# A change to a kernel

A Trainium2 kernel in raw Bass. Each change is traced through the code before it is run; then its result is given, and at the end why.

## The inputs

The reference program's inputs, by name, type and shape:

~~~text
x: float32 [4, 384, 48, 48]
L0_conv_conv_w: float32 [384, 1, 7, 7]
L0_conv_bn_gamma: float32 [384]
L0_conv_bn_beta: float32 [384]
L0_conv_bn_mean: float32 [384]
L0_conv_bn_var: float32 [384]
L0_conv_ln_gamma: float32 [384]
L0_conv_ln_beta: float32 [384]
L0_conv_qkv_w: float32 [1152, 384]
L0_conv_qkv_b: float32 [1152]
L0_conv_proj_w: float32 [384, 384]
L0_conv_proj_b: float32 [384]
L1_conv_dw_w: float32 [384, 1, 7, 7]
L1_conv_dw_b: float32 [384]
L1_conv_ln_g: float32 [384]
L1_conv_ln_b: float32 [384]
L1_conv_w1: float32 [384, 1536]
L1_conv_b1: float32 [1536]
L1_conv_grn_g: float32 [1536]
L1_conv_grn_b: float32 [1536]
L1_conv_w2: float32 [1536, 384]
L1_conv_b2: float32 [384]
~~~

## The kernel

This version passes the check below. Parts that the changes do not touch are left out, as marked.

~~~python
from contextlib import ExitStack
from itertools import product
import numpy as np
import concourse.bass as bass
from concourse import mybir
from concourse.alu_op_type import AluOpType as ALU
F32 = mybir.dt.float32
F32R = mybir.dt.float32r
ACT = mybir.ActivationFunctionType
AX = mybir.AxisListType
B, C, H, W = 4, 384, 48, 48
N = H * W
P = 128
CT = C // P
HEADS, HD = 8, 48
CHUNK = 384
NCH = N // CHUNK
FH = 4 * C
FT = FH // P
PR, PW = 8, 4
PS = PR * PW
PC = P // PS
PG = C // PC
RB, WB = H // PR, W // PW
RUN = RB * WB
TALL = (RB + 1) * WB
TAPS = 6 * PS
KS = 7
LATE = KS // 2
HALF_S = PS // 2
# ... lines 31 to 34 left out
def f32(ap):
    return ap.bitcast(F32)
# ... lines 37 to 51 left out
def half_pieces(n):
    return ((HALF_S, PS, WB),) if n % 2 else ((0, EARLY_S, 0), (EARLY_S, HALF_S, WB))
def at_least(eng, sem, count):
    if not isinstance(count, int) or count > 0:
        eng.wait_ge(sem, count)
class SplitWeights:
    PIECE = 1152
    def __init__(self, nc, held, staged, tag, *sources):
# ... lines 60 to 63 left out
        self.raw = [staged.enter_context(nc.sbuf_tensor(f"{tag}_raw{n}", [P, w], F32)) for n, w in enumerate(widths)]
# ... lines 65 to 68 left out
    def load(self, sp):
        for raw, src in zip(self.raw, self.sources):
            sp.dma_start(raw[:], src).then_inc(self.arrived, 16)
    def round(self, act, i):
        n, cut = self.cuts[i]
        if i == 0:
            act.wait_ge(self.arrived, 16 * len(self.sources))
        act.activation(self.hi[n][:, cut], self.raw[n][:, cut], ACT.Copy).then_inc(self.rounded, 1)
    def low(self, dve, i):
        n, cut = self.cuts[i]
        dve.wait_ge(self.rounded, i + 1)
        dve.tensor_tensor(self.lo[n][:, cut], self.raw[n][:, cut], f32(self.hi[n][:, cut]), ALU.subtract).then_inc(self.ready, 1)
def conv_stage(nc, tag, src, taps, affine, dst, beside, nb=B):
    BESIDE_AT = {8 * (i + 1): i for i in range(len(beside.cuts))}
    assert max(BESIDE_AT) < PG
    with ExitStack() as ctx:
        def sb(name, shape, dt=F32):
            return ctx.enter_context(nc.sbuf_tensor(f"{tag}_{name}", shape, dt))
        def psum(name, shape):
# ... lines 88 to 94 stand in the diff
        x_hi = sb("x_hi", [P, 3, WB + 2, RB + 2, nb], F32R)
        x_lo = sb("x_lo", [P, 3, WB + 2, RB + 2, nb], F32R)
        par = sb("par", [P, affine.shape[1], PG])
        scale, shift = sb("scale", [P, PG]), sb("shift", [P, PG])
        tmp = sb("tmp", [P, 3, PG])
        eps_bn = sb("eps_bn", [P, 1])
        res = sb("res", [P, 3, nb, RB + 1, WB])
        acc = psum("acc", [P, 3, 512])
        x_in = [sem(f"x_in{k}") for k in range(3)]
        tap_in = [sem(f"tap_in{k}") for k in range(3)]
        stored = [sem(f"stored{k}") for k in range(3)]
        par_in, zeroed, bn_sd, bn_dve = sem("par_in"), sem("zeroed"), sem("bn_sd"), sem("bn_dve")
        raw_zeroed = sem("raw_zeroed")
        x_hi_made, x_lo_made = sem("x_hi_made"), sem("x_lo_made")
        band_hi_made, band_lo_made = sem("band_hi_made"), sem("band_lo_made")
        conv_done, res_made = sem("conv_done"), sem("res_made")
        src_v = (src.rearrange("(g c) s b n -> g (c s) b n", c=PC) if len(src.shape) == 4 else
                 src.rearrange("b (g c) (s n) -> g (c s) b n", c=PC, s=PS))
        dst_v = dst.rearrange("(g c) s b n -> g (c s) (b n)", c=PC)
# ... lines 114 to 118 left out
        def inner(t, k):
            return t[:, k, 1:WB + 1, 1:RB + 1, :]
        def within(g):
            return g < PG
        def uses(g, k):
            return (g - k) // 3
        block = ctx.enter_context(nc.Block())
        @block.sync
        def _(sp):
            def load(g):
                k, use = g % 3, g // 3
                at_least(sp, x_lo_made, g - 2)
                sp.dma_start(x_raw[:, k].rearrange("p b r w -> p b (r w)"), src_v[g]).then_inc(x_in[k], 16)
                at_least(sp, band_lo_made, g - 2)
                if g < 3:
# ... lines 134 to 140 stand in the diff
            load(2)
            beside.load(sp)
            for g in range(3, PG):
                load(g)
            for k in range(3):
                sp.wait_ge(stored[k], PG // 3 * 16)
        @block.scalar
        def _(act):
# ... lines 149 to 155 stand in the diff
                act.activation(res[:, k].rearrange("p b r w -> p w r b"), acc[:, k, 0:nb * (RB + 1) * WB].rearrange(
                    "p (w r b) -> p w r b", r=RB + 1, b=nb), ACT.Identity,
                               scale=scale[:, bass.ds(g, 1)], bias=shift[:, bass.ds(g, 1)]).then_inc(res_made, 1)
            def store(g, k):
                act.wait_ge(res_made, g + 1)
                act.dma_start(dst_v[g], res[:, k].rearrange("p b r w -> p (b r w)")).then_inc(stored[k], 16)
            def body(g, k):
                if within(g + 1):
                    band(g + 1, (k + 1) % 3)
                if not isinstance(g, int) or g >= 2:
                    store(g - 2, (k + 1) % 3)
                act.wait_ge(x_in[k], uses(g, k) * 16 + 16)
                at_least(act, conv_done, g - 2)
                act.activation(inner(x_hi, k), x_raw[:, k].rearrange("p b r w -> p w r b"), ACT.Copy).then_inc(x_hi_made, 1)
                if g >= 1:
                    finish(g - 1, (k + 2) % 3)
                if g in BESIDE_AT:
                    beside.round(act, BESIDE_AT[g])
            band(0, 0)
            act.wait_ge(par_in, 16)
            act.wait_ge(zeroed, 2)
            if batch_norm:
                act.activation(tmp[:, 0], par[:, 3], ACT.Sqrt, bias=eps_bn[:, 0:1]).then_inc(bn_sd, 1)
            act.wait_ge(bn_dve, steps_bn)
            groups(act, body)
            finish(PG - 1, (PG - 1) % 3)
            for g in (PG - 2, PG - 1):
                store(g, g % 3)
        @block.vector
        def _(dve):
# ... lines 186 to 192 stand in the diff
                dve.tensor_tensor(inner(x_lo, k), x_raw[:, k].rearrange("p b r w -> p w r b"), f32(inner(x_hi, k)),
                                  ALU.subtract).then_inc(x_lo_made, 1)
                if within(g + 1):
                    band(g + 1, (k + 1) % 3)
                if g - 1 in BESIDE_AT:
                    beside.low(dve, BESIDE_AT[g - 1])
            dve.memset(eps_bn[:], 1e-5)
            dve.memset(f32(x_hi[:]), 0.0).then_inc(zeroed, 1)
            dve.memset(f32(x_lo[:]), 0.0).then_inc(zeroed, 1)
            dve.wait_ge(par_in, 16)
            if batch_norm:
                dve.wait_ge(bn_sd, 1)
                dve.reciprocal(tmp[:, 1], tmp[:, 0]).then_inc(bn_dve, 1)
                dve.wait_ge(bn_dve, 1)
                dve.tensor_tensor(scale[:], par[:, 0], tmp[:, 1], ALU.mult).then_inc(bn_dve, 1)
# ... lines 208 to 210 left out
                dve.tensor_tensor(shift[:], par[:, 1], tmp[:, 2], ALU.subtract).then_inc(bn_dve, 1)
# ... lines 212 to 218 left out
        def _(pool):
            for k in range(3):
                pool.memset(band_raw[:, k], 0.0).then_inc(raw_zeroed, 1)
                pool.wait_ge(raw_zeroed, k + 1)
        @block.tensor
        def _(pe):
            def body(g, k):
                pe.wait_ge(band_hi_made, g + 1)
                pe.wait_ge(x_lo_made, g + 1)
                at_least(pe, res_made, g - 2)
                for j, (mat, x) in enumerate(((band_hi, x_hi), (band_hi, x_lo), (band_lo, x_hi))):
                    if j == 2:
                        pe.wait_ge(band_lo_made, g + 1)
                    for o in range(2):
                        for e in range(3):
                            last = pe.matmul(acc[:, k, 0:nb * (RB + 1) * WB],
# ... lines 235 to 239 left out
def qkv_stage(nc, ident, x, local, ln_g, ln_b, w, qb, kb, q_outs, k_outs, v_out, nb=B):
    S = nb * NCH
    NT = CHUNK // P
    OUTS = NT + 2 * CT
    with ExitStack() as ctx:
        def sb(name, shape, dt=F32):
            return ctx.enter_context(nc.sbuf_tensor(f"n_{name}", shape, dt))
        def psum(name, shape):
            return ctx.enter_context(nc.psum_tensor(f"n_{name}", shape, F32))
        def sem(name):
            return ctx.enter_context(nc.semaphore(f"n_{name}"))
# ... lines 251 to 261 left out
        full = sb("full", [P, 2, CT, CHUNK])
# ... lines 263 to 280 left out
        normed, full_made, hi_made, lo_made = sem("normed"), sem("full_made"), sem("hi_made"), sem("lo_made")
# ... lines 282 to 300 left out
        def _(sp):
# ... lines 302 to 316 left out
            for it in range(S + 3):
# ... lines 318 to 321 left out
                if it % 3 == 1 and it // 3 + 1 < 2 * nb:
# ... lines 323 to 340 left out
        def _(dve):
# ... lines 342 to 357 left out
            def normal(which, j, t):
                dve.tensor_scalar(nrm[:, which, j % 2, t], ps_tok[:, t, 0:C], mv[:, t, 0:1], rstd[:, t:t + 1],
                                  ALU.subtract, ALU.mult).then_inc(normed, 1)
            def v_low(s, j, t):
# ... lines 362 to 364 left out
                dve.tensor_tensor(f32r(v[:, j % 2, t, :, 1, :]), slot(j, t).rearrange("p (h d) -> p h d", d=HD),
                                  v[:, j % 2, t, :, 0, :], ALU.subtract).then_inc(out_taken, 1)
            def k_low(s, j, t):
# ... lines 368 to 370 left out
                dve.scalar_tensor_tensor(out=k_lo[:, j % 2, t], in0=slot(j, NT + t), scalar=qk_bias[:, 1, t:t + 1],
                                         in1=f32(k_hi[:, j % 2, t]), op0=ALU.add, op1=ALU.subtract).then_inc(out_taken, 1)
# ... lines 373 to 411 left out
        def _(act):
# ... lines 413 to 421 left out
            def v_high(s, j, t):
# ... lines 423 to 425 left out
                act.activation(f32r(v[:, j % 2, t, :, 0, :]), slot(j, t).rearrange("p (h d) -> p h d", d=HD),
                               ACT.Copy).then_inc(v_hi_made, 1)
# ... lines 428 to 432 left out
            def high(n, m, t):
                act.wait_ge(full_made, n * CT + t + 1)
                act.activation(hi[:, m, t], full[:, m, t], ACT.Copy).then_inc(hi_made, 1)
            def body(it, j):
# ... lines 437 to 446 left out
                if turns:
                    at_least(act, lo_made, (n - 1) * CT)
                    at_least(act, out_done, (n - 1) * OUTS)
                    for t in range(CT):
                        affine(full[:, m, t], n * 2, t).then_inc(full_made, 1)
# ... lines 452 to 468 left out
                if ends:
                    at_least(act, q_stored, (s - 1) * 32)
                    for t in range(CT):
                        act.wait_ge(out_taken, s * OUTS + NT + CT + t + 1)
                        act.activation(q_hi[:, k, t], q_full[:, k, t], ACT.Copy).then_inc(q_hi_made, 1)
            chunks(act, body)
        @block.gpsimd
        def _(pool):
            def body(it, j):
                s, n = it - 2, it - 1
                k, m = j % 2, (j + 1) % 2
                if earlier(it, 1):
                    at_least(pool, out_done, (n - 1) * OUTS)
                    for t in range(CT):
                        pool.wait_ge(hi_made, n * CT + t + 1)
                        pool.tensor_tensor(lo[:, m, t], full[:, m, t], f32(hi[:, m, t]), ALU.subtract).then_inc(lo_made, 1)
                if earlier(it, 2):
                    at_least(pool, q_stored, (s - 1) * 32)
                    for t in range(CT):
                        pool.wait_ge(q_hi_made, s * CT + t + 1)
                        pool.tensor_tensor(q_lo[:, k, t], q_full[:, k, t], f32(q_hi[:, k, t]), ALU.subtract).then_inc(q_lo_made, 1)
            chunks(pool, body)
        @block.tensor
        def _(pe):
# ... lines 493 to 523 left out
            def body(it, j):
# ... lines 525 to 543 left out
                if earlier(it, 1):
                    pe.wait_ge(full_made, n * CT + CT)
# ... lines 546 to 549 left out
def attend_stage(nc, ident, q_in, k_in, v_in, out, nb=B):
    NHEAD = nb * HEADS
    KT = N // P
    PAIRS = KT // 2
    STEPS = NCH * PAIRS
    LAG = 4
# ... lines 556 to 559 left out
    assert UNITS == STEPS and (2 * STEPS) % SLOTS == 0
# ... lines 561 to 569 left out
    AHEAD = STEPS - MAX_FROM
    assert (NHEAD - 2) % TURN == 0 and TURN % 2 == 0
    HALF = STEPS // 2
    COMB_AT = {PAIRS * c + PAIRS - 1 + LAG + 2: c for c in range(NCH)}
    LO_DVE = [n for n in range(STEPS) if n % 2 == 1]
    ON_DVE = {n: i for i, n in enumerate(LO_DVE)}
    ON_POOL = {n: i for i, n in enumerate(n for n in range(STEPS) if n not in ON_DVE)}
    with ExitStack() as ctx:
        def sb(name, shape, dt=F32):
            return ctx.enter_context(nc.sbuf_tensor(f"a_{name}", shape, dt))
        def psum(name, shape):
            return ctx.enter_context(nc.psum_tensor(f"a_{name}", shape, F32))
        def sem(name):
            return ctx.enter_context(nc.semaphore(f"a_{name}"))
# ... lines 584 to 621 left out
        def slot(par, n):
            return (par * STEPS + n) % SLOTS
        def back(h, n, d):
            return (h, n - d) if n >= d else (h - 1, n - d + STEPS)
        def bodies(body, eng):
            body(-1, 1, main=False, prev=False, nxt=True)
            body(0, 0, main=True, prev=False, nxt=True)
            with eng.Fori(0, (NHEAD - 2) // TURN) as i:
                for j in range(1, TURN + 1):
                    body(i * TURN + j, j % 2, main=True, prev=True, nxt=True)
            body(NHEAD - 1, 1, main=True, prev=True, nxt=False)
            body(NHEAD, 0, main=False, prev=True, nxt=False)
# ... lines 634 to 637 left out
        def max_unit(h, par, n, main, nxt):
            if n >= MAX_FROM and nxt:
                return h + 1, 1 - par, n - MAX_FROM
            if n < MAX_FROM and main:
                return h, par, n + STEPS - MAX_FROM
# ... lines 643 to 645 left out
        def _(sp):
            def load(g):
                b, h = g // HEADS, g % HEADS
                sp.wait_ge(q_k_hi_in, g * 64)
                at_least(sp, s_done, (g - 1) * STEPS)
# ... lines 651 to 661 left out
                at_least(sp, o_done, (g - 1) * STEPS)
# ... lines 663 to 691 left out
        def _(pool):
# ... lines 693 to 703 left out
            def body(h, par, main, prev, nxt):
                for n in range(STEPS):
                    if main and n in ON_POOL:
                        pool.wait_ge(e_hi_made, h * STEPS + n + 1)
                        at_least(pool, o_done, h * STEPS + n - SLOTS + 1)
                        e = slot(par, n)
                        pool.tensor_tensor(e_lo[:, e], e_full[:, e], f32(e_hi[:, e]), ALU.subtract).then_inc(lo_pool, 1)
            bodies(body, pool)
        @block.scalar
        def _(act):
            def hi_of(h, par, n):
                act.wait_ge(e_made, h * STEPS + n + 1)
                at_least(act, o_done, h * STEPS + n - SLOTS + 1)
                act.activation(e_hi[:, slot(par, n)], e_full[:, slot(par, n)], ACT.Copy).then_inc(e_hi_made, 1)
            def take_out(h, c):
                act.wait_ge(o_done, h * STEPS + PAIRS * (c + 1))
                at_least(act, comb_done, h * NCH + c - 1)
                act.activation(o_t[:, c % 2], ps_o[0:ROW + 1, 0:CHUNK], ACT.Copy).then_inc(o_out, 1)
            def row_of_maxima(h, par, half):
                act.wait_ge(row_turned, h * 2 + half + 1)
                at_least(act, row_in[half], h * 16)
                act.activation(f32r(mx_row[:, half]), ps_x[0:HQ, 0:P], ACT.Copy, scale=-1.0).then_inc(row_out, 1)
# ... lines 726 to 730 left out
            def body(h, par, main, prev, nxt):
                for n in range(STEPS):
                    c, r = divmod(n - LAG - 1, PAIRS)
                    if main and n >= LAG + PAIRS and r == PAIRS - 1:
                        take_out(h, c)
                    if prev and n == LAG:
                        take_out(h - 1, NCH - 1)
                    if main:
                        act.wait_ge(s_done, h * STEPS + n + 1)
                        p_h, p_n = back(h, n, SLOTS)
                        if prev or n >= SLOTS:
# ... lines 742 to 746 left out
                    if n == 0 and prev:
                        hi_of(h - 1, 1 - par, STEPS - 1)
                    if nxt and n == FOLD_0_AT + TURN_LAG:
                        row_of_maxima(h + 1, 1 - par, 0)
                    if main and n == FOLD_1_AT + TURN_LAG:
# ... lines 752 to 754 left out
        def _(dve):
# ... lines 756 to 760 left out
            def lo_of(h, par, n):
                dve.wait_ge(e_hi_made, h * STEPS + n + 1)
                at_least(dve, o_done, h * STEPS + n - SLOTS + 1)
                e = slot(par, n)
                dve.tensor_tensor(e_lo[:, e], e_full[:, e], f32(e_hi[:, e]), ALU.subtract).then_inc(lo_dve, 1)
# ... lines 766 to 787 left out
            def body(h, par, main, prev, nxt):
                for n in range(STEPS):
                    unit = max_unit(h, par, n, main, nxt)
                    if unit is not None:
                        maxima(*unit)
                    if prev and n < 2 and n - 2 + STEPS in ON_DVE:
                        lo_of(h - 1, 1 - par, n - 2 + STEPS)
                    if main and n >= 2 and n - 2 in ON_DVE:
                        lo_of(h, par, n - 2)
                    if main and n in COMB_AT:
                        normalise(h, COMB_AT[n])
                    if prev and n + STEPS in COMB_AT:
                        normalise(h - 1, COMB_AT[n + STEPS])
                    if nxt and n == FOLD_0_AT:
                        fold(h + 1, 1 - par, 0)
                    if main and n == FOLD_1_AT:
# ... lines 804 to 806 left out
        def _(pe):
# ... lines 808 to 827 left out
            def scores(h, par, n):
# ... lines 829 to 834 left out
                at_least(pe, e_made, h * STEPS + n - 1)
# ... lines 836 to 844 left out
            def products(h, par, n):
                c, r = divmod(n, PAIRS)
                if n == 0:
                    pe.wait_ge(v_in_sem, (h + 1) * 16)
                if r == 0:
                    at_least(pe, o_out, h * NCH + c)
                pe.wait_ge(e_hi_made, h * STEPS + n + 1)
                wait_lo(pe, h, n)
                for j, part in enumerate((e_hi, e_lo)):
                    for t in range(2):
                        last = pe.matmul(ps_o[0:ROW + 1, 0:CHUNK], v[:, par, 2 * r + t, 0:ROW + 1], part[:, slot(par, n), t],
                                         start=r == 0 and j == 0 and t == 0, stop=r == PAIRS - 1 and j == 1 and t == 1)
                last.then_inc(o_done, 1)
            def combine(h, c):
                take_ps_x(o_made, h * NCH + c + 1)
                pe.wait_ge(o_out, h * NCH + c + 1)
                for t in range(3):
                    last = pe.matmul(ps_x[:, t * (HD + 1):(t + 1) * (HD + 1)], o_t[:, c % 2, t * P:(t + 1) * P],
                                     comb[:], start=True, stop=True)
                last.then_inc(comb_done, 1)
            def turn(h, par, half):
                take_ps_x(row_out, h * 2 + half + 1)
                pe.wait_ge(mx_fin, h * 2 + half + 1)
                pe.transpose(ps_x[0:HQ, 0:P], mx[:, par, half * HQ:(half + 1) * HQ], ident[:]).then_inc(row_turned, 1)
            def body(h, par, main, prev, nxt):
# ... lines 870 to 875 stand in the diff
                    if unit is not None:
                        maxima(*unit)
                    if main and n in COMB_AT:
                        combine(h, COMB_AT[n])
                    if prev and n + STEPS in COMB_AT:
                        combine(h - 1, COMB_AT[n + STEPS])
                    if nxt and n == FOLD_0_AT + TURN_LAG:
# ... lines 883 to 892 stand in the diff
    T3 = CHUNK // P
    with ExitStack() as ctx:
        def sb(name, shape, dt=F32):
            return ctx.enter_context(nc.sbuf_tensor(f"p_{name}", shape, dt))
        def psum(name, shape):
            return ctx.enter_context(nc.psum_tensor(f"p_{name}", shape, F32))
        def sem(name):
            return ctx.enter_context(nc.semaphore(f"p_{name}"))
        w_hi, w_lo = (part[2][:].rearrange("p (t n) -> p t n", t=CT) for part in (w.hi, w.lo))
        vb = sb("vb", [P, CT])
        pb = sb("pb", [P, CT])
        o_tok = sb("o_tok", [P, 2, T3, C])
        res = sb("res", [P, 3, CT, CHUNK])
        o_hi = sb("o_hi", [P, 2, CT, CHUNK], F32R)
# ... lines 907 to 911 left out
        hi_made, lo_made, y_done, y_made, stored = (sem("hi_made"), sem("lo_made"), sem("y_done"), sem("y_made"),
# ... lines 913 to 918 left out
        def _(sp):
            sp.dma_start(vb[:], v_bias.rearrange("(t p) -> p t", p=P), allow_slow_non_contiguous=True).then_inc(par_in, 16)
            sp.dma_start(pb[:], p_bias.rearrange("(t p) -> p t", p=P), allow_slow_non_contiguous=True).then_inc(par_in, 16)
            for it in range(S + 2):
                if it < S:
# ... lines 924 to 927 left out
                    at_least(sp, y_made, (it - 2) * CT)
                    sp.dma_start(res[:, it % 3], x_v[it // NCH, :, :, (it % NCH) * CHUNK:(it % NCH + 1) * CHUNK]).then_inc(res_in, 16)
                if it >= 2:
                    s = it - 2
                    at_least(sp, stored, s * 16)
                    sp.wait_ge(y_made, s * CT + CT)
# ... lines 934 to 945 left out
        def _(dve):
            dve.wait_ge(par_in, 32)
            for it in range(S + 1):
                if it < S:
                    for t in range(CT):
                        dve.wait_ge(hi_made, it * CT + t + 1)
                        dve.scalar_tensor_tensor(out=o_lo[:, it % 2, t], in0=ps_t[:, t, 0:CHUNK], scalar=vb[:, t:t + 1],
                                                 in1=f32(o_hi[:, it % 2, t]), op0=ALU.add,
                                                 op1=ALU.subtract).then_inc(lo_made, 1)
                if it >= 1:
# ... lines 956 to 958 left out
                    for t in range(CT):
                        dve.wait_ge(y_done, s * CT + t + 1)
                        dve.scalar_tensor_tensor(out=yt[:, s % 2, t], in0=ps_y[:, t, 0:CHUNK], scalar=pb[:, t:t + 1],
                                                 in1=res[:, s % 3, t], op0=ALU.add, op1=ALU.add).then_inc(y_made, 1)
        @block.tensor
        def _(pe):
# ... lines 965 to 972 left out
            def mul(s, k):
                pe.wait_ge(lo_made, (s + 1) * CT)
                for m in range(CT):
                    at_least(pe, y_made, (s - 1) * CT + m + 1)
# ... lines 977 to 986 left out
def mlp_stage(nc, ident, ones, src, ln_g, ln_b, w, b1, grn_g, grn_b, b2, y, out, nb=B):
    with ExitStack() as ctx:
        def sb(name, shape, dt=F32):
            return ctx.enter_context(nc.sbuf_tensor(f"m_{name}", shape, dt))
        def psum(name, shape):
            return ctx.enter_context(nc.psum_tensor(f"m_{name}", shape, F32))
        def sem(name):
            return ctx.enter_context(nc.semaphore(f"m_{name}"))
        NF = NCH * FT
        NC3 = NCH * CT
        w1_hi, w1_lo = (part[0][:].rearrange("p (t n) -> p t n", t=CT) for part in (w.hi, w.lo))
        w2_hi, w2_lo = (part[1][:].rearrange("p (t n) -> p t n", t=FT) for part in (w.hi, w.lo))
        hid = sb("hid", [P, FT, N])
        io = sb("io", [P, CT, CHUNK])
        full = sb("full", [P, CT, CHUNK])
        x_hi, x_lo = sb("x_hi", [P, CT, CHUNK], F32R), sb("x_lo", [P, CT, CHUNK], F32R)
        h_hi, h_lo = sb("h_hi", [P, 2, CHUNK], F32R), sb("h_lo", [P, 2, CHUNK], F32R)
        junk = sb("junk", [P, CHUNK])
        par = sb("par", [P, 3, FT])
        bias2, gam, bet = sb("bias2", [P, CT]), sb("gam", [P, CT]), sb("bet", [P, CT])
        sq = sb("sq", [P, FT, NCH])
        tot, gx, nx, gn, scale = (sb(n, [P, FT]) for n in ("tot", "gx", "nx", "gn", "scale"))
        mean = sb("mean", [P, 3])
        NT = CHUNK // P
        st, mv, sd, rstd, eps = sb("st", [P, NT, 6]), sb("mv", [P, NT, 2]), sb("sd", [P, NT]), sb("rstd", [P, NT]), sb("eps", [P, 1])
        ps_h, ps_y, ps_ln = psum("ps_h", [P, 3, 512]), psum("ps_y", [P, CT, 512]), psum("ps_ln", [P, 2, 512])
        ps_sum = ps_ln[:, 1, 0:FT]
# ... lines 1014 to 1020 stand in the diff
        h_used, y_done, y_made, stored = sem("h_used"), sem("y_done"), sem("y_made"), sem("stored")
        USES = FT - 1
        TOK_AT, SD_AT, NORMAL_AT = 2, 2, 3
        CH_AT = {7: 0, 8: 1, 9: 2}
        X_AT = {2: 0, 3: 1, 4: 2}
        NEXT_LN, NEXT_X = 3, 4
        NEXT_STATS, NEXT_SD, NEXT_NORMAL = {2: 0, 3: 1, 4: 2}, 5, {6: 0, 7: 1, 8: 2}
        NEXT_CH = {9: 0, 10: 1, 11: 2}
        def slot_used(eng, b, n):
            c, f = divmod(n - 2, FT)
            if n < 2:
                at_least(eng, y_done, b * NC3)
            elif f == FT - 1:
                eng.wait_ge(y_done, (b * NCH + c + 1) * CT)
# ... lines 1035 to 1037 left out
        def pieces(c):
            found, at = [], c * CHUNK
            while at < (c + 1) * CHUNK:
                s, r = divmod(at, RUN)
                shift = 0 if s < EARLY_S else WB
                if r or (s + 1) * RUN > (c + 1) * CHUNK:
                    upto = min((s + 1) * RUN, (c + 1) * CHUNK)
                    found.append((at - c * CHUNK, s, s + 1, shift + r, shift + r + upto - at))
                else:
                    last = min((c + 1) * CHUNK // RUN, EARLY_S if s < EARLY_S else PS)
                    upto = last * RUN
                    found.append((at - c * CHUNK, s, last, shift, shift + RUN))
                at = upto
            return found
        PIECES = [len(pieces(c)) * CT * 16 for c in range(NCH)]
        def landed(u):
# ... lines 1054 to 1062 stand in the diff
            at = max(u % NCH, 1) * CHUNK
            return hid[:, CT:2 * CT, at:at + CHUNK]
        block = ctx.enter_context(nc.Block())
        @block.sync
        def _(sp):
            def raw(u):
# ... lines 1069 to 1075 stand in the diff
                        sp.dma_start(raw_of(u)[:, t, at:at + (s1 - s0) * (n1 - n0)].rearrange("p (s n) -> p s n", n=n1 - n0),
                                     src[t * P:(t + 1) * P, s0:s1, b, n0:n1]).then_inc(raw_in, 16)
            def results(b):
                for c in range(NCH):
                    if c == 0:
                        sp.wait_ge(to_tok, (b + 1) * NC3)
                    at_least(sp, stored, (b * NCH + c) * 16)
                    sp.dma_start(io[:], y_v[b, c]).then_inc(res_in, 16)
                    sp.wait_ge(y_made, b * NC3 + (c + 1) * CT)
                    sp.dma_start(out_v[b, c], io[:]).then_inc(stored, 16)
# ... lines 1086 to 1091 stand in the diff
            for i, v in enumerate((b1, grn_g, grn_b)):
# ... lines 1093 to 1100 stand in the diff
            sp.wait_ge(stored, nb * NCH * 16)
        @block.scalar
        def _(act):
            def affine(u, t):
                act.wait_ge(to_ch, u * 3 + t + 1)
                if t == 0:
                    at_least(act, x_lo_made, u * CT)
                act.activation(full[:, t], ps_ln[:, (t + 1) % 2, 0:CHUNK], ACT.Identity, scale=gam[:, t:t + 1],
                               bias=bet[:, t:t + 1]).then_inc(full_made, 1)
            def deviation(u):
                act.wait_ge(stats, (u + 1) * 2 * NT)
                act.activation(sd[:], mv[:, :, 1], ACT.Sqrt, bias=eps[:, 0:1]).then_inc(sd_made, 1)
# ... lines 1113 to 1127 stand in the diff
                        if c + 1 < NCH and f == SD_AT:
                            deviation(u + 1)
                        if c + 1 < NCH and f in CH_AT:
                            affine(u + 1, CH_AT[f])
            def down(b):
                act.wait_ge(tot_made, b + 1)
                act.activation(gx[:], tot[:], ACT.Sqrt).then_inc(gx_made, 1)
                for n in range(NF):
                    c, f = divmod(n, FT)
                    act.wait_ge(scaled, b * NF + n + 1)
                    slot_used(act, b, n)
                    act.activation(h_hi[:, n % 2], hid[:, f, c * CHUNK:(c + 1) * CHUNK], ACT.Copy).then_inc(h_hi_made, 1)
                    if b + 1 < nb and c == NEXT_LN and f == NEXT_SD:
# ... lines 1141 to 1154 stand in the diff
                down(b)
        @block.vector
        def _(dve):
            def statistics(u, t):
                dve.wait_ge(to_tok, u * 3 + t + 1)
                dve.bn_stats(st[:, t], tok_of(u)[:, t, 0:C]).then_inc(stats, 1)
            def moments(u):
                dve.wait_ge(stats, u * 2 * NT + NT)
                for t in range(NT):
                    dve.bn_aggr(mv[:, t], st[:, t]).then_inc(stats, 1)
            def inverse(u):
                dve.wait_ge(sd_made, u + 1)
                dve.reciprocal(rstd[:], sd[:]).then_inc(rs_made, 1)
                at_least(dve, to_ch, u * 3)
                dve.wait_ge(rs_made, u + 1)
# ... lines 1170 to 1178 stand in the diff
                dve.tensor_reduce(tot[:], sq[:], AX.X, ALU.add).then_inc(tot_made, 1)
                dve.wait_ge(gsum_done, b + 1)
                dve.tensor_reduce(mean[:, 0:1], ps_sum, AX.X, ALU.add).then_inc(grn_step, 1)
                at = b * GRN
                dve.wait_ge(grn_step, at + 1)
                dve.tensor_scalar(mean[:, 1:2], mean[:, 0:1], 1.0 / FH, 1e-6, ALU.mult, ALU.add).then_inc(grn_step, 1)
                dve.wait_ge(grn_step, at + 2)
                dve.reciprocal(mean[:, 2:3], mean[:, 1:2]).then_inc(grn_step, 1)
                dve.wait_ge(grn_step, at + 3)
                dve.tensor_scalar(nx[:], gx[:], mean[:, 2:3], None, ALU.mult).then_inc(grn_step, 1)
                dve.wait_ge(grn_step, at + 4)
                dve.tensor_tensor(gn[:], nx[:], par[:, 1], ALU.mult).then_inc(grn_step, 1)
                dve.wait_ge(grn_step, at + 5)
                dve.tensor_scalar(scale[:], gn[:], 1.0, None, ALU.add).then_inc(grn_step, 1)
# ... lines 1193 to 1201 stand in the diff
                            for t in range(NT):
                                statistics(u + 1, t)
                            moments(u + 1)
                        if c + 1 < NCH and f == NORMAL_AT:
# ... lines 1206 to 1214 stand in the diff
                dve.wait_ge(res_in, (b * NCH + c + 1) * 16)
                for t in range(CT):
                    dve.wait_ge(y_done, (b * NCH + c) * CT + t + 1)
                    dve.scalar_tensor_tensor(out=io[:, t], in0=ps_y[:, t, 0:CHUNK], scalar=bias2[:, t:t + 1],
                                             in1=io[:, t], op0=ALU.add, op1=ALU.add).then_inc(y_made, 1)
            def affine(b, n):
                c, f = divmod(n, FT)
                part = hid[:, f, c * CHUNK:(c + 1) * CHUNK]
                dve.tensor_scalar(part, part, scale[:, f:f + 1], par[:, 2, f:f + 1], ALU.mult, ALU.add).then_inc(scaled, 1)
            def down(b):
                grn(b)
                dve.wait_ge(grn_step, (b + 1) * GRN)
                affine(b, 0)
                for c in range(NCH):
                    ahead = (b + 1) * NCH if b + 1 < nb else None
                    for f in range(FT):
                        n = c * FT + f
                        if n + 1 < NF:
                            affine(b, n + 1)
                        dve.wait_ge(h_hi_made, b * NF + n + 1)
                        slot_used(dve, b, n)
                        dve.tensor_tensor(h_lo[:, n % 2], hid[:, f, c * CHUNK:(c + 1) * CHUNK], f32(h_hi[:, n % 2]),
                                          ALU.subtract).then_inc(h_lo_made, 1)
                        if f == 0 and c > 0:
                            sums(b, c - 1)
                        if ahead is not None and c == NEXT_LN:
                            if f in NEXT_STATS:
                                statistics(ahead, NEXT_STATS[f])
                                if NEXT_STATS[f] == NT - 1:
                                    moments(ahead)
                            if f in NEXT_NORMAL:
                                if NEXT_NORMAL[f] == 0:
# ... lines 1247 to 1252 stand in the diff
            for t in range(NT):
                statistics(0, t)
            moments(0)
            inverse(0)
# ... lines 1257 to 1262 stand in the diff
                up(b)
                down(b)
        @block.tensor
# ... lines 1266 to 1271 stand in the diff
                    last.then_inc(to_tok, 1)
            def channels(u, c):
                pe.wait_ge(normed, u * 3 + 3)
                at_least(pe, full_made, u * 3 + c - 1)
                for t in range(3):
                    last = pe.transpose(ps_ln[:, (c + 1) % 2, t * P:(t + 1) * P], nrm_of(u)[:, t, c * P:(c + 1) * P], ident[:])
                last.then_inc(to_ch, 1)
            def up(b, c):
                u = b * NCH + c
                for f in range(FT):
                    n = c * FT + f
                    if c + 1 < NCH and f == TOK_AT:
                        tokens(u + 1)
                    if c + 1 < NCH and f in CH_AT:
                        channels(u + 1, CH_AT[f])
# ... lines 1287 to 1294 stand in the diff
                            last.then_inc(x_free, 1)
                    last.then_inc(h_done, 1)
            def down(b, c):
                for f in range(FT):
                    n = c * FT + f
                    if b + 1 < nb and c == NEXT_LN and f == TOK_AT:
                        tokens((b + 1) * NCH)
                    if b + 1 < nb and c == NEXT_LN and f in NEXT_CH:
                        channels((b + 1) * NCH, NEXT_CH[f])
                    pe.wait_ge(h_hi_made, b * NF + n + 1)
                    pe.wait_ge(h_lo_made, b * NF + n + 1)
                    for m in range(CT):
                        if f == 0:
                            at_least(pe, y_made, (b * NCH + c - 1) * CT + m + 1)
                        for j, (wp, hp) in enumerate(((w2_hi, h_hi), (w2_hi, h_lo), (w2_lo, h_hi))):
                            last = pe.matmul(ps_y[:, m, 0:CHUNK], wp[:, f, m * P:(m + 1) * P], hp[:, n % 2],
                                             start=f == 0 and j == 0, stop=f == FT - 1 and j == 2)
                        if f == FT - 1:
                            last.then_inc(y_done, 1)
                    if f < FT - 1:
# ... lines 1315 to 1319 left out
            for b in range(nb):
# ... lines 1321 to 1324 left out
                pe.wait_ge(full_made, (b + 1) * NC3)
# ... lines 1326 to 1328 left out
def build(nc, a, out):
# ... lines 1330 to 1333 left out
    local, local1 = scratch("local", (C, PS, B, TALL)), scratch("local1", (C, PS, B, TALL))
# ... lines 1335 to 1349 left out
def kernel(**inputs):
# ... lines 1351 to 1355 left out
    def by_group(table):
        return np.broadcast_to(table.reshape(-1, PG, PC).transpose(2, 0, 1)[:, None], (PC, PS, table.shape[0], PG)).reshape(P, -1, PG)
    def padded(taps):
        out = np.zeros((PG, PC, PR, PW, 2, 3, PR, PW), np.float32)
        taps = taps.reshape(PG, PC, KS, KS)
        for hi, wi, o, e, row, col in product(range(PR), range(PW), range(2), range(3), range(PR), range(PW)):
            down = PR * (1 - o) + hi - (row + PR - LATE) % PR
            right = PW * (1 - e) + wi - col + LATE
            if 0 <= down < KS and 0 <= right < KS:
                out[:, :, hi, wi, o, e, row, col] = taps[:, :, down, right]
# ... lines 1366 to 1369 left out
    arrays = {
        "x": x.transpose(0, 1, 3, 5, 2, 4).reshape(B, C, N),
        "x_conv": x.transpose(1, 3, 5, 0, 2, 4).reshape(C, PS, B, RUN),
# ... lines 1373 to 1392 left out
~~~

## The check

Each version is built for the chip and then run in the instruction-level simulator with its race detector on. The run must end, and the outputs must be finite and agree with the reference within bounds. A version can fail by a data race, a semaphore race, a deadlock, NaN or inf, wrong values, a read of memory that it has not written, or a refusal by the build. The simulator fills memory that was never written with NaN and refuses most reads of bytes that still belong to an earlier tile. The race detector takes semaphore waits and drains, with what follows from them, as order. Queue order serves between TensorE's matmuls and transposes, except in the row-tile case below; on another engine it does not order a compute instruction's write after an earlier compute instruction's read, whatever the distance. It also counts as data races, when nothing orders them, two engines on one PSUM bank and 32-partition quadrant, reads included; two matmuls from different row tiles of one tiling mode into one bank and quadrant; and two Pool instructions in which different Q7 cores both read or both write the same 16 partitions, the cores being counted from each operand's start partition. A wait on an engine's compute instruction covers its earlier compute instructions. Most reads of SBUF or PSUM bytes last written under another tensor's name are refused, padding included.

## Change 1, to the kernel above

~~~diff
--- before.py
+++ after.py
@@ -88,7 +88,7 @@
             return ctx.enter_context(nc.psum_tensor(f"{tag}_{name}", shape, F32))
         def sem(name):
             return ctx.enter_context(nc.semaphore(f"{tag}_{name}"))
-        band_raw = sb("band_raw", [P, 3, 6, PC, PS])
+        band_raw = sb("band_raw", [P, 3, PC, 6, PS])
         band_hi = sb("band_hi", [P, 3, 6, PC, PS], F32R)
         band_lo = sb("band_lo", [P, 3, 6, PC, PS], F32R)
         x_raw = sb("x_raw", [P, 3, nb, RB, WB])
@@ -134,7 +134,7 @@
                     sp.wait_ge(raw_zeroed, g + 1)
                 for c in range(PC):
                     rows = slice(c * PS, (c + 1) * PS)
-                    sp.dma_start(band_raw[rows, k, :, c, :], taps[g, rows].rearrange("p (o s) -> p o s", s=PS)).then_inc(tap_in[k], 16)
+                    sp.dma_start(band_raw[rows, k, c].rearrange("p o s -> p (o s)"), taps[g, rows]).then_inc(tap_in[k], 16)
             load(0)
             sp.dma_start(par[:], affine).then_inc(par_in, 16)
             load(1)
@@ -149,7 +149,7 @@
             def band(g, k):
                 act.wait_ge(tap_in[k], (uses(g, k) + 1) * PC * 16)
                 at_least(act, conv_done, g - 2)
-                act.activation(band_hi[:, k], band_raw[:, k], ACT.Copy).then_inc(band_hi_made, 1)
+                act.activation(band_hi[:, k], band_raw[:, k].rearrange("p c o s -> p o c s"), ACT.Copy).then_inc(band_hi_made, 1)
             def finish(g, k):
                 act.wait_ge(conv_done, g + 1)
                 at_least(act, stored[k], uses(g, k) * 16)
@@ -186,7 +186,7 @@
             def band(g, k):
                 dve.wait_ge(band_hi_made, g + 1)
                 at_least(dve, conv_done, g - 2)
-                dve.tensor_tensor(band_lo[:, k], band_raw[:, k], f32(band_hi[:, k]), ALU.subtract).then_inc(band_lo_made, 1)
+                dve.tensor_tensor(band_lo[:, k], band_raw[:, k].rearrange("p c o s -> p o c s"), f32(band_hi[:, k]), ALU.subtract).then_inc(band_lo_made, 1)
             def body(g, k):
                 at_least(dve, conv_done, g - 2)
                 dve.wait_ge(x_hi_made, g + 1)
@@ -870,6 +870,10 @@
                 if prev:
                     free[0] = (o_made, (h - 1) * NCH + NCH - 1)
                 for n in range(STEPS):
+                    if prev and n < LAG:
+                        products(h - 1, 1 - par, n - LAG + STEPS)
+                    if main and n >= LAG:
+                        products(h, par, n - LAG)
                     if main:
                         scores(h, par, n)
                     unit = max_unit(h, par, n, main, nxt)
@@ -883,10 +887,6 @@
                         turn(h + 1, 1 - par, 0)
                     if main and n == FOLD_1_AT + TURN_LAG:
                         turn(h, par, 1)
-                    if prev and n < LAG:
-                        products(h - 1, 1 - par, n - LAG + STEPS)
-                    if main and n >= LAG:
-                        products(h, par, n - LAG)
             bodies(body, pe)
 def project_stage(nc, ident, o, w, v_bias, p_bias, x, y, nb=B):
     S = nb * NCH
@@ -1014,7 +1014,7 @@
         par_in, raw_in, res_in = sem("par_in"), sem("raw_in"), sem("res_in")
         to_tok, stats, sd_made, rs_made, normed, to_ch, full_made, eps_made = (sem(n) for n in (
             "to_tok", "stats", "sd_made", "rs_made", "normed", "to_ch", "full_made", "eps_made"))
-        x_free, x_hi_made, x_lo_made = sem("x_free"), sem("x_hi_made"), sem("x_lo_made")
+        x_free, x_hi_made, x_mid_made, x_lo_made = sem("x_free"), sem("x_hi_made"), sem("x_mid_made"), sem("x_lo_made")
         h_done, h_made, sq_made = sem("h_done"), sem("h_made"), sem("sq_made")
         tot_made, gx_made, gsum_done, grn_step = sem("tot_made"), sem("gx_made"), sem("gsum_done"), sem("grn_step")
         scaled, h_hi_made, h_lo_made = sem("scaled"), sem("h_hi_made"), sem("h_lo_made")
@@ -1054,9 +1054,9 @@
             return u // NCH * sum(PIECES) + sum(PIECES[:u % NCH + 1])
         y_v = y.rearrange("b (t p) (s n) -> b s p t n", p=P, n=CHUNK)
         out_v = out.rearrange("b (t p) (s n) -> b s p t n", p=P, n=CHUNK)
-        first_raw = hid[:, 0:CT, CHUNK:2 * CHUNK]
+        early_raw = [hid[:, 0:CT, (c + 1) * CHUNK:(c + 2) * CHUNK] for c in range(2)]
         def raw_of(u):
-            return io if u % NCH else first_raw
+            return io if u % NCH > 1 else early_raw[u % NCH]
         def tok_of(u):
             return ps_h if u and u % NCH == 0 else ps_y
         def nrm_of(u):
@@ -1069,7 +1069,7 @@
                 b, c = divmod(u, NCH)
                 if c:
                     sp.wait_ge(to_tok, u * 3)
-                if c == 1:
+                if c == 2:
                     at_least(sp, stored, b * NCH * 16)
                 for at, s0, s1, n0, n1 in pieces(c):
                     for t in range(CT):
@@ -1086,6 +1086,8 @@
                     if c == 1 and b + 1 < nb:
                         sp.wait_ge(h_lo_made, b * NF + 2 * FT)
                         raw((b + 1) * NCH)
+                    if c == NEXT_X and b + 1 < nb:
+                        raw((b + 1) * NCH + 1)
             raw(0)
             for part, v in ((gam, ln_g), (bet, ln_b), (bias2, b2)):
                 sp.dma_start(part[:], v.rearrange("(t p) -> p t", p=P), allow_slow_non_contiguous=True).then_inc(par_in, 16)
@@ -1093,8 +1095,6 @@
                 sp.dma_start(par[:, i], v.rearrange("(t p) -> p t", p=P), allow_slow_non_contiguous=True).then_inc(par_in, 16)
             raw(1)
             for b in range(nb):
-                if b:
-                    raw(b * NCH + 1)
                 for c in range(2, NCH):
                     raw(b * NCH + c)
                 results(b)
@@ -1113,15 +1113,17 @@
             def x_high(u, t):
                 act.wait_ge(full_made, u * 3 + t + 1)
                 act.activation(x_hi[:, t], full[:, t], ACT.Copy).then_inc(x_hi_made, 1)
+            def x_highs(u):
+                at_least(act, x_free, u)
+                for t in (0, 2):
+                    x_high(u, t)
             def up(b):
                 for c in range(NCH):
                     u = b * NCH + c
-                    if c:
-                        act.wait_ge(x_free, u)
-                        for t in range(CT):
-                            x_high(u, t)
                     for f in range(FT):
                         n = c * FT + f
+                        if c + 1 < NCH and f == FT - 1:
+                            x_highs(u + 1)
                         act.wait_ge(h_done, b * NF + n + 1)
                         act.activation(hid[:, f, c * CHUNK:(c + 1) * CHUNK], ps_h[:, f % 3, 0:CHUNK], ACT.Gelu,
                                        bias=par[:, 0, f:f + 1]).then_inc(h_made, 1)
@@ -1141,14 +1143,14 @@
                         deviation((b + 1) * NCH)
                     if b + 1 < nb and c == NEXT_LN and f in NEXT_CH:
                         affine((b + 1) * NCH, NEXT_CH[f])
-                    if b + 1 < nb and c == NEXT_X and f in X_AT:
+                    if b + 1 < nb and c == NEXT_X and f in X_AT and X_AT[f] != 1:
                         x_high((b + 1) * NCH, X_AT[f])
             act.wait_ge(eps_made, 1)
             deviation(0)
             act.wait_ge(par_in, 96)
             for t in range(CT):
                 affine(0, t)
-            for t in range(CT):
+            for t in (0, 2):
                 x_high(0, t)
             for b in range(nb):
                 up(b)
@@ -1170,9 +1172,17 @@
             def normal(u, t):
                 dve.tensor_scalar(nrm_of(u)[:, t], tok_of(u)[:, t, 0:C], mv[:, t, 0:1], rstd[:, t:t + 1],
                                   ALU.subtract, ALU.mult).then_inc(normed, 1)
+            def x_mid(u):
+                at_least(dve, x_free, u)
+                dve.wait_ge(full_made, u * 3 + 2)
+                dve.tensor_copy(x_hi[:, 1], full[:, 1]).then_inc(x_mid_made, 1)
             def x_low(u, t):
-                dve.wait_ge(x_hi_made, u * CT + t + 1)
-                at_least(dve, h_done, u * FT)
+                if t == 0:
+                    at_least(dve, h_done, u * FT)
+                if t == 1:
+                    dve.wait_ge(x_mid_made, u + 1)
+                else:
+                    dve.wait_ge(x_hi_made, u * 2 + t // 2 + 1)
                 dve.tensor_tensor(x_lo[:, t], full[:, t], f32(x_hi[:, t]), ALU.subtract).then_inc(x_lo_made, 1)
             def grn(b):
                 dve.wait_ge(sq_made, (b + 1) * NF)
@@ -1193,9 +1203,6 @@
             def up(b):
                 for c in range(NCH):
                     u = b * NCH + c
-                    if c:
-                        for t in range(CT):
-                            x_low(u, t)
                     for f in range(FT):
                         n = c * FT + f
                         if c + 1 < NCH and f == TOK_AT:
@@ -1206,9 +1213,14 @@
                             inverse(u + 1)
                             for t in range(NT):
                                 normal(u + 1, t)
+                        if c + 1 < NCH and f == FT - 1:
+                            x_mid(u + 1)
                         dve.wait_ge(h_made, b * NF + n + 1)
                         at_least(dve, sq_made, b * NF + n)
                         part = hid[:, f, c * CHUNK:(c + 1) * CHUNK]
+                        if c + 1 < NCH and f == FT - 1:
+                            for t in range(CT):
+                                x_low(u + 1, t)
                         dve.tensor_tensor_reduce(junk[:], part, part, 1.0, 0.0, ALU.mult, ALU.add,
                                                  sq[:, f, c:c + 1]).then_inc(sq_made, 1)
             def sums(b, c):
@@ -1247,6 +1259,8 @@
                                     inverse(ahead)
                                 normal(ahead, NEXT_NORMAL[f])
                         if ahead is not None and c == NEXT_X and f in X_AT:
+                            if X_AT[f] == 0:
+                                x_mid(ahead)
                             x_low(ahead, X_AT[f])
                 sums(b, NCH - 1)
             dve.memset(eps[:], 1e-6).then_inc(eps_made, 1)
@@ -1257,6 +1271,7 @@
             for t in range(NT):
                 normal(0, t)
             dve.wait_ge(par_in, 96)
+            x_mid(0)
             for t in range(CT):
                 x_low(0, t)
             for b in range(nb):
@@ -1266,6 +1281,8 @@
         def _(pe):
             def tokens(u):
                 pe.wait_ge(raw_in, landed(u))
+                if u % NCH == 1:
+                    at_least(pe, y_made, u // NCH * NC3)
                 for t in range(NT):
                     for c in range(CT):
                         last = pe.transpose(tok_of(u)[:, t, c * P:(c + 1) * P], raw_of(u)[:, c, t * P:(t + 1) * P], ident[:])
@@ -1287,8 +1304,13 @@
                     at_least(pe, h_made, b * NF + n - 2)
                     for j, (wp, xp) in enumerate(((w1_hi, x_hi), (w1_lo, x_hi), (w1_hi, x_lo))):
                         for t in range(CT):
-                            if f == 0 and j != 1:
-                                pe.wait_ge(x_lo_made if j else x_hi_made, u * CT + t + 1)
+                            if f == 0 and j == 2:
+                                pe.wait_ge(x_lo_made, u * CT + t + 1)
+                            if f == 0 and j == 0:
+                                if t == 1:
+                                    pe.wait_ge(x_mid_made, u + 1)
+                                else:
+                                    pe.wait_ge(x_hi_made, u * 2 + t // 2 + 1)
                             last = pe.matmul(ps_h[:, f % 3, 0:CHUNK], wp[:, t, f * P:(f + 1) * P], xp[:, t],
                                              start=j == 0 and t == 0, stop=j == 2 and t == CT - 1)
                         if f == FT - 1 and j == 1:
~~~

### Trace

1. Hunks in order.
- conv: `band_raw` becomes `[P, 3, PC, 6, PS]`. The tap DMA, the ScalarE copy and the VectorE subtract follow with views.
- attend: PE issues `products` before `scores` in each step.
- mlp: a new semaphore `x_mid_made`; `early_raw` holds units 0 and 1 in `hid`; `raw(b*NCH+1)` moves into `results` at c = 4; the `stored` wait moves from c = 1 to c = 2.
- mlp: ScalarE makes `x_hi` tiles 0 and 2, VectorE makes tile 1. Both move to f = 11 of the previous chunk, with `x_low`. PE gets a `y_made` wait in `tokens` and new x waits.

2. Conv, shapes. PC = 4, PS = 32. `band_raw[rows, k, c]` is [32, 6, 32], flattened to [32, 192], against `taps[g, rows]` of 6·32 columns: equal. The view `"p c o s -> p o c s"` gives [128, 6, 4, 32], the shape of `band_hi[:, k]`. Is it legal? Three free dims is what `x_raw ... "p w r b"` already takes in the same two instruction kinds. Dim 0 stays the partition.

3. Conv, order. The memset still covers `band_raw[:, k]`, and `raw_zeroed` precedes the first loads. A reload is held by `at_least(sp, band_lo_made, g - 2)`: for g = 3, `band_lo_made` ≥ 1 means slot 0 was read by VectorE, which itself waited for the ScalarE read through `band_hi_made`. Size is unchanged.

4. Attend: can the earlier `products` starve? At PE step n it handles unit n-4. It waits for `e_hi` of n-4, which ScalarE makes about one step after its exponential, so from scores n-3 at most; PE issued those already. VectorE's low part of n-4 is at its step n-2, behind PE step n-2 work. At r = 0, n = 4 + PAIRS(c+1), the wait is `o_out` ≥ h·NCH + c + 1, made by `take_out(h, c)` at ScalarE step n, ahead of `act.wait_ge(s_done, h * STEPS + n + 1)`. Its need, `o_done` of PAIRS(c+1), was issued at PE step n-1. For a head's first unit (n = 4), `if prev and n == LAG: take_out(h - 1, NCH - 1)` also stands ahead of the `s_done` wait. No cycle on the printed lines; the sync engine's V-load code is partly left out.

5. Attend: does any consumer of `o_done` lean on scores of the same step? The printed ones, `hi_of`, the Pool and VectorE low parts, `take_out` and the reload, guard `e_hi`, `e_lo`, `ps_o` and probably V, all touched by `products`. K and Q loads use `s_done`. The `ps_x` calls keep their relative order. Nothing printed loses cover.

6. Mlp raw buffers. Unit 0 uses `hid[:, 0:3, 384:768]`, unit 1 `hid[:, 0:3, 768:1152]`; `nrm_of` uses rows 3:6, so no overlap. First trip: raw(1) waits `to_tok` ≥ 3, PE reads it in `tokens(1)` at c = 0, f = 2. Gelu overwrites chunk 2 only at c = 2, behind `h_done`, later on PE than `tokens(1)`.

7. Later trip, raw(7). It follows `sp.wait_ge(y_made, b * NC3 + (c + 1) * CT)` with c = 4, so 15. That comes from `sums(0, 4)` on VectorE at chunk 5, f = 0, after all h_lo work on chunk 2; each h_lo waited for `h_hi_made`, so the ScalarE reads and in-place affines are done too. Its own wait `to_tok` ≥ 21 is met by `tokens(6)` in down chunk 3, f = 2, itself fed by raw(6) from results c = 1. The issue order 0,1,…,5,6,7,8 keeps `landed(u)` cumulative: raw(8) waits `to_tok` ≥ 24, so it cannot fill raw(7)'s count.

8. Does `io` lose protection? Unit 2 is now its first raw use, and `if c == 2: at_least(sp, stored, b * NCH * 16)` guards it. The removed indirect cover of `ps_y` is the other matter: unit 7's tokens could overwrite what `sums(0, 5)` reads. `at_least(pe, y_made, u // NCH * NC3)` asks for 18, the full set. VectorE runs those sums before `up(1)`, needing only earlier PE work and the loaded `io`; closed. For u = 1 the earlier `ps_y` readers, `normal(0)`, precede `x_low(0)`, which PE waited for at f = 0.

9. New x counts. ScalarE makes two per unit: t = 0 gives u·2+1, t = 2 gives u·2+2, matching both PE and `x_low`. `x_mid_made` is u+1. All three `x_hi` tiles are awaited at j = 0 before j = 1 reads them.

10. Overwrites. `x_mid(u)` writes `x_hi[:, 1]`, which `x_low(u-1, 1)` read on the same engine; queue order does not serve. It waits `x_free` ≥ u, posted by PE at f = 11, j = 1, and PE had waited `x_lo_made` at f = 0. So both the PE reads and that VectorE read are behind it. ScalarE's `x_highs` has the same wait. In down, `x_high(6, ·)` has none, yet ScalarE consumed every `h_done` of `up`. `x_lo` is guarded at t = 0 by `h_done` ≥ u·12, which also blocks the later tiles in the queue. `full` is rewritten after `x_lo_made` ≥ u·3, covering all three readers.

11. Does f = 11 deadlock? ScalarE waits `x_free` ≥ u+1 before Gelu 11. PE f = 11 needs `h_made` ≥ 9 for c = 0, Gelus 0 to 8, done. VectorE `x_mid(u+1)` needs `full_made` for t = 1, from f = 8. Then `h_made` 12, then `x_low` with `h_done` 12: PE is through. PE's next f = 0 waits for these lows. In down, `x_mid(ahead)` at chunk 4 needs affines from chunk 3, f = 9 and 10. At start, `x_mid(0)` needs two affines, which wait on no x work.

12. Operand: `dve.tensor_copy(x_hi[:, 1], full[:, 1])` writes F32R in SBUF, as VectorE already writes `x_lo`. The Trainium skill says VectorE computes in fp32 and does not describe F32R rounding; the low part subtracts the stored value, so the split stays consistent if the store rounds.

13. The riskiest new access is the raw(7) DMA into `hid` chunk 2, closed by the `y_made` wait at c = 4; next is `ps_y` in `tokens(7)`, closed by its added wait. No fault found. The forecast is a pass; the remaining doubt is F32R copying and the unseen attend lines.

Verdict before the run: it passes the check (chance of passing: 88 in 100).

### Result

The version passed the check. It also gave the right result on a Trainium2 chip.

## Why change 1 passed

A near version failed with a data race:

~~~text
PsumBankConflict: PSUM bank conflict (core 0): PE WRITE(m_ps_y) and the earlier DVE READ(m_ps_y) both use PSUM bank 3, partitions 0-31, and nothing orders them: the earlier instruction is DVE instruction #4754 and engine PE is only synchronized with DVE instructions through #4753.
[cut]
~~~

From that version to this one:

~~~diff
--- before.py
+++ after.py
@@ -1282,4 +1282,6 @@
             def tokens(u):
                 pe.wait_ge(raw_in, landed(u))
+                if u % NCH == 1:
+                    at_least(pe, y_made, u // NCH * NC3)
                 for t in range(NT):
                     for c in range(CT):
~~~

The easiest place to break is the first use of `ps_y` after an image ends. `tokens(7)`, in chunk 0 of the second image, has PE transpose into `ps_y`, while VectorE's `sums(0, NCH - 1)` still reads `ps_y` for the last chunk of the first image.

Before the change, unit 7's raw load came after `results(0)` and waited for `stored`; that implied the full `y_made` count of 18, so the `raw_in` wait in `tokens` covered those reads. Now the load is issued in `results` at `c == NEXT_X`, after `y_made` reaches only 15, into `hid`.

PE's other wait, `h_lo_made`, covers VectorE up to the last low part. `sums(0, 5)` comes next. This fits the near version's message: PE is synchronized through DVE #4753, and the uncovered read is #4754 on bank 3, the first bank of `ps_y`. The message does not name the calls, so likely #4754 is `sums(0, 5)` at t = 0.

The line `at_least(pe, y_made, u // NCH * NC3)` asks for 18 and restores the order. The deciding rule is the checker's, shown in the message; the Trainium skill's PSUM page also says a TensorE write and a VectorE read on one bank and quadrant collide on the chip. The near version on a chip: not run.

The trace in hindsight. The forecast was right. Step 8 decided it: it noticed the removed indirect cover of `ps_y`, named `sums(0, 5)` against unit 7's tokens, and closed the pair with the wait for 18. Step 13 ranked the `hid` load above it, but named both.

The recounts agree: `to_tok` 21 and 24 and `y_made` 15 in step 7, `h_made` 9 and `full_made` from f = 8 in step 11.

Step 4 leans on left-out ScalarE lines for when `e_hi` is made, and step 5's "probably V" is a guess. The simulator run settles the attend order for the checker, and the right result on the chip settles step 12's doubt about the F32R copy for this kernel's bounds.

To carry over. When a load is moved earlier or to another buffer, list what its old waits implied for other memory, here the PSUM bank that the load's consumer writes, and find the line that now gives that order.
